# A change to a kernel

A Trainium2 kernel in raw Bass. Each change is traced through the code before it is run; then its result is given, and at the end why.

## The inputs

From the reference program:

~~~python
kernel_name = 'mk_adaln_d1_jaxref_r2_370ba4'
~~~

The reference program's inputs, by name, type and shape:

~~~text
L0_attn_x: float32 [8, 2048, 512]
L0_attn_time_decay: float32 [512]
L0_attn_time_first: float32 [512]
L0_attn_Wk: float32 [512, 512]
L0_attn_Wv: float32 [512, 512]
L0_attn_Wr: float32 [512, 512]
L0_attn_Wo: float32 [512, 512]
L0_attn_ln_gamma: float32 [512]
L0_attn_ln_beta: float32 [512]
L0_ffn_router_w0: float32 [512, 32]
L0_ffn_wg0: float32 [32, 512, 256]
L0_ffn_wu0: float32 [32, 512, 256]
L0_ffn_wd0: float32 [32, 256, 512]
L0_ffn_router_w1: float32 [512, 32]
L0_ffn_wg1: float32 [32, 512, 256]
L0_ffn_wu1: float32 [32, 512, 256]
L0_ffn_wd1: float32 [32, 256, 512]
L0_c: float32 [8, 512]
L0_wmod: float32 [512, 3072]
~~~

## The kernel

This version passes the check below. Parts that the changes do not touch are left out, as marked.

~~~python
from contextlib import ExitStack
import concourse.bass as bass
import concourse.mybir as mybir
P = 128
F32 = mybir.dt.float32
F32R = mybir.dt.float32r
BF16 = mybir.dt.bfloat16
U32 = mybir.dt.uint32
ALU = mybir.AluOpType
ACT = mybir.ActivationFunctionType
AX_X = mybir.AxisListType.X
EPS = 1e-5
TT = 512
TJ = TT // P
BANK = 512
NBANK = 8
CA1, SA, CB1, SB, GA, GBH = range(6)
# ... lines 18 to 20 left out
def wait(eng, sem, value):
    if isinstance(value, int) and value <= 0:
        return
    eng.wait_ge(sem, value)
def gate(eng, *waits):
    waits = [(sem, value if isinstance(value, int) else eng.to_reg(value)) for sem, value in waits]
    if not isinstance(waits[0][1], int):
        eng.wait_ge(waits[0][0], 1)
    for sem, value in waits:
        wait(eng, sem, value)
def cnt(b, s, per, k):
    if isinstance(b, int):
        return (4 * b + s) * per + k
    return b * (4 * per) + (s * per + k)
def dcnt(b, s, k=1):
    q = 16 * k
    if isinstance(b, int):
        return (2 * b + s // 2 + 1) * q
    return b * (2 * q) + (s // 2 + 1) * q
def jobs_of(s):
    first = (0, 4, 7, 10, 14)
    return range(first[s], first[s + 1])
JOBS = 14
SPLITS = 12
def jn(b, j, per, k):
# ... lines 46 to 53 stand in the diff
PARTS = ((0, 2048), (1024, 3072), (4096, 5120))
def build(nc, x, vec, wkvr, wo, rw, wex, cT, wmod, out):
    B, T, C = x.shape
    N = B * T
    KC = C // P
    STEPS = N // TT
    SPB = T // TT
    G, E = 2, rw.shape[1] // 2
    GE = G * E
    H = 256
    WROW = KC * 2 * H + (H // P) * C
    ROWS = GE * N // P
    TILES = 2 * N // P + E
    SLOTS = G * TILES
    COLS = -(-SLOTS // P)
    assert SPB == 4 and KC == 4 and C == BANK and TILES % 8 == 0 and N % P == 0 and E == B * 4
    assert GROUPS * SPB % NBANK == 0 and SPLITS == 3 * 4 and WROW == 3 * 1024
    xf = x.rearrange("b t c -> (b t) c")
    mod_d = nc.dram_tensor("mod_d", (B, 6 * C), F32, kind="Internal").ap()
    h2g_d = nc.dram_tensor("h2g_d", (N + P, 2 * C), F32, kind="Internal").ap()
    list_d = nc.dram_tensor("list_d", ((ROWS + 1) * P, 2), F32, kind="Internal").ap()
    wsp_d = nc.dram_tensor("wsp_d", (GE * P, 2 * WROW), F32, kind="Internal").ap()
    with ExitStack() as whole:
        ident = whole.enter_context(nc.sbuf_tensor("ident", [P, P], F32))
# ... lines 78 to 83 left out
def stage_a(nc, L):
    B, KC, GE, E, G, C = L["B"], L["KC"], L["GE"], L["E"], L["G"], L["C"]
    N, wex, out = L["N"], L["wex"], L["out"]
# ... lines 87 to 89 left out
    R = TJ * G
    with ExitStack() as ctx:
        def sb(name, shape, dt=F32):
            return ctx.enter_context(nc.sbuf_tensor(name, shape, dt))
        def sem(name):
            return nc.alloc_semaphore(name)
        xin = sb("xin", [P, 4, TJ, C])
        hb = sb("hb", [P, TJ, C])
        h2T = sb("h2T", [P, KC, TT])
        xTh = sb("xTh", [P, KC, TT], F32R)
        xTl = sb("xTl", [P, KC, TT], F32R)
        wTh = sb("wTh", [P, 3, KC, C], F32R)
        wTl = sb("wTl", [P, 3, KC, C], F32R)
        woh = sb("woh", [P, KC, C], F32R)
        wol = sb("wol", [P, KC, C], F32R)
        pw = sb("pw", [P, KC, TT])
        gs = sb("gs", [P, KC, 4])
        cs = sb("cs", [P, TT + 1])
        total = sb("total", [P, KC])
        kb = sb("kb", [P, TT])
        sg = sb("sg", [P, 2, TT])
        kv = sb("kv", [P, TT])
        wk = sb("wk", [P, TT])
        aa = sb("aa", [P, 2, TT])
# ... lines 114 to 126 stand in the diff
        nm = sb("nm", [P, R])
        d2 = sb("d2", [P, R])
        e2 = sb("e2", [P, R])
        den = sb("den", [P, R])
        hit = sb("hit", [P, 2, R, E])
        hits = sb("hits", [P, TJ, GE], BF16)
        qq = sb("qq", [P, TJ, GE])
        slf = sb("slf", [P, 2, R])
        mod = sb("mod", [P, 5, C])
        iota = sb("iota", [P, E])
        ones = sb("ones", [P, 1])
        tri = sb("tri", [P, P], BF16)
        oneb = sb("oneb", [P, P], BF16)
        bias = sb("bias", [P, 3, KC])
        tdc = sb("tdc", [P, KC])
        tfc = sb("tfc", [P, KC])
        gmc = sb("gmc", [P, KC])
        btc = sb("btc", [P, KC])
        half = sb("half", [P, TJ])
        stf, mvf, vaf, rsf = sb("stf", [P, TJ, 6]), sb("mvf", [P, TJ, 2]), sb("vaf", [P, TJ]), sb("rsf", [P, TJ])
        nmg = sb("nmg", [P, TJ])
        stg, mvg, vag, rsg = sb("stg", [P, TJ, 6]), sb("mvg", [P, TJ, 2]), sb("vag", [P, TJ]), sb("rsg", [P, TJ])
        stb, mvb, vab, rsb = sb("stb", [P, TJ, 6]), sb("mvb", [P, TJ, 2]), sb("vab", [P, TJ]), sb("rsb", [P, TJ])
        setup(nc, L, locals())
        x_in = [sem(f"x_in{i}") for i in range(4)]
# ... lines 152 to 158 stand in the diff
        logit_done = sem("logit_done")
        frontT_done = sem("frontT_done")
        out_done = sem("out_done")
        rank_done = sem("rank_done")
        k_biased = sem("k_biased")
        r_sig = sem("r_sig")
        s_hi = sem("s_hi")
        h2T_copied = sem("h2T_copied")
        lg_copied = sem("lg_copied")
        x_hi = sem("x_hi")
        stg_hi = sem("stg_hi")
        exped = sem("exped")
        z_ready = sem("z_ready")
        s_ready, s_split = sem("s_ready"), sem("s_split")
        f_rstd, g_rstd, b_rstd = sem("f_rstd"), sem("g_rstd"), sem("b_rstd")
        f_stats, f_aggr, f_var = sem("f_stats"), sem("f_aggr"), sem("f_var")
        h_half, h_ready = sem("h_half"), sem("h_ready")
        g_stats, g_aggr, g_var = sem("g_stats"), sem("g_aggr"), sem("g_var")
        g_nm = sem("g_nm")
        totaled = sem("totaled")
        x_split = sem("x_split")
        kv_ready, carry, wk_ready, scan = sem("kv_ready"), sem("carry"), sem("wk_ready"), sem("scan")
        wkv_ready = sem("wkv_ready")
        x1_ready = sem("x1_ready")
        b_stats, b_aggr, b_var = sem("b_stats"), sem("b_aggr"), sem("b_var")
        h2_half, h2_ready = sem("h2_half"), sem("h2_ready")
        top_max, top_idx = sem("top_max"), sem("top_idx")
        top_kept, idx_f, hit_ready, hits_ready = sem("top_kept"), sem("idx_f"), sem("hit_ready"), sem("hits_ready")
        rank_read, base_moved, at_hit, at_sum = sem("rank_read"), sem("base_moved"), sem("at_hit"), sem("at_sum")
        slot_ready, id_ready, w_ready = sem("slot_ready"), sem("id_ready"), sem("w_ready")
        wo_scaled, stg_lo = sem("wo_scaled"), sem("stg_lo")
# ... lines 190 to 196 left out
        def bank_free(pe, b, s, q):
            at = s * GROUPS + q - NBANK
            while isinstance(b, int) and at > -GROUPS and not worked(4 * b + at // GROUPS, at % GROUPS):
# ... lines 200 to 217 left out
        def _(sp):
            def load_x(b, s):
                row = (b * (4 * TT) + s * TT) if s < 4 else ((b + 1) % B) * (4 * TT) + (s - 4) * TT
                gate(sp, (x1_out, cnt(b, s - 4, 16, 16)), (h2_half, cnt(b, s - 4, 4, 4)))
                sp.dma_start(xin[:, s % 4], xf[bass.ds(row, TT), :].rearrange("(j p) c -> p j c", p=P)
                             ).then_inc(x_in[s % 4], 16)
            def store_x1(b, s):
                wait(sp, x1_ready, cnt(b, s, 4, 4))
                row = b * (4 * TT) + s * TT
                sp.dma_start(out[bass.ds(row, TT), :].rearrange("(j p) c -> p j c", p=P), xin[:, s % 4]
                             ).then_inc(x1_out, 16)
            def store_h2(b, s):
                wait(sp, h2_ready, cnt(b, s, 4, 4))
                row = b * (4 * TT) + s * TT
                sp.dma_start(h2g_d[bass.ds(row, TT), 0:C].rearrange("(j p) c -> p j c", p=P), h2[:]
                             ).then_inc(h2_out, 16)
            def spread_gate(b):
                sp.dma_start(h2g_d[bass.ds(b * (4 * TT), 4 * TT), C:2 * C],
                             mod_d[bass.ds(b, 1), GBH * C:(GBH + 1) * C].to_broadcast([4 * TT, C])
                             ).then_inc(gb_out, 16)
            def load_mod(b, first, n, sem_):
                sp.dma_start(mod[:, first:first + n, :].rearrange("p r c -> p (r c)"),
                             mod_d[bass.ds(b, 1), first * C:(first + n) * C].to_broadcast([P, n * C])
                             ).then_inc(sem_, 16)
            def split_at(b, j):
                e, part = (j - 2) // 3, (j - 2) % 3
                return bass.ds(b * (4 * P) + e * P, P), part
            def stage_out(b, j):
# ... lines 246 to 281 stand in the diff
            load_mod(0, CA1, 2, modf_in)
# ... lines 283 to 288 stand in the diff
            sp.dma_start(list_d[ROWS * P:(ROWS + 1) * P, :].rearrange("n c -> (n c)").unsqueeze(0),
                         pattern[0:1, 0:2 * P]).then_inc(listed, 16)
            zero = hit[:].rearrange("p k r e -> p (k r e)")
            for half in range(2):
                sp.dma_start(h2g_d[N:N + P, half * C:(half + 1) * C], zero).then_inc(zeroed, 16)
            sp.dma_start(out[N:N + P, :], zero).then_inc(zeroed, 16)
            for s in range(4):
                step(0, s, True)
            with sp.Fori(1, B) as b:
                for s in range(4):
                    step(b, s, False)
            store_x1(B, -1)
            store_h2(B, -1)
            stage_out(B - 1, JOBS - 1)
            sp.wait_ge(x1_out, 16 * 4 * B)
            sp.wait_ge(h2_out, 16 * 4 * B)
            sp.wait_ge(gb_out, 16 * B)
            sp.wait_ge(stg_out, 32 * SPLITS * B)
            for par in range(2):
# ... lines 308 to 313 stand in the diff
                nc.tensor.matmul(o, lh, rh, start=first, stop=False)
                nc.tensor.matmul(o, lh, rl, start=False, stop=False)
                return nc.tensor.matmul(o, ll, rh, start=False, stop=last)
            def project(b, s, dc, parts=(0, 1, 2)):
                d = slice(dc * P, (dc + 1) * P)
                for w in parts:
                    q = PROJ[dc][w]
                    bank_free(pe, b, s, q)
                    for k in range(KC):
                        if dc == 0 and w == 0:
                            pe.wait_ge(x_split, cnt(b, s, 4, k + 1))
                        last = split3(bank(s, q), wTh[:, w, k, d], wTl[:, w, k, d],
                                      xTh[:, k, :], xTl[:, k, :], k == 0, k == KC - 1)
                    last.then_inc(proj_done, 1)
            def back(b, s):
                pe.wait_ge(h2_ready, cnt(b, s - 1, 4, 4))
                for k in range(KC):
                    bank_free(pe, b, s, BACKT + k)
                    for j in range(TJ):
                        last = nc.tensor.transpose(bank(s, BACKT + k)[:, j * P:(j + 1) * P],
                                                   h2[:, j, k * P:(k + 1) * P], ident[:])
                    last.then_inc(backT_done, 1)
            def logits(b, s):
# ... lines 337 to 352 left out
            def output(b, s):
                pe.wait_ge(s_split, cnt(b, s - 1, 4, 4))
                if s == 1:
                    pe.wait_ge(stg_lo, jn(b, 1, 1, 1))
# ... lines 357 to 392 left out
                step(0, s, True)
            with pe.Fori(1, B) as b:
                for s in range(4):
                    step(b, s, False)
            output(B, 0)
            ranks(B, 0)
            back(B, 0)
            logits(B, 0)
            ranks(B, 1)
        @block.scalar
        def _(act):
            def chunk_k(b, s, dc):
                act.wait_ge(proj_done, cnt(b, s, 12, 3 * dc + 1))
                wait(act, kv_ready, cnt(b, s, 4, dc))
                nc.scalar.activation(kb[:], bank(s, PROJ[dc][0]), ACT.Identity,
                                     bias=bias[:, 0, dc:dc + 1]).then_inc(k_biased, 1)
            def chunk_r(b, s, dc):
                act.wait_ge(proj_done, cnt(b, s, 12, 3 * dc + 3))
                wait(act, s_split, cnt(b, s, 4, dc - 1))
                nc.scalar.activation(sg[:, dc % 2, :], bank(s, PROJ[dc][2]), ACT.Sigmoid,
                                     bias=bias[:, 2, dc:dc + 1]).then_inc(r_sig, 1)
            def hi(b, s, dc):
                act.wait_ge(s_ready, cnt(b, s, 4, dc + 1))
# ... lines 416 to 435 stand in the diff
                    act.wait_ge(backT_done, cnt(b, s - 1, 4, k + 1))
                    wait(act, logit_done, cnt(b, s - 2, 1, 1))
                    if k == 0 and isinstance(b, int) and b == 0 and s == 1:
                        act.wait_ge(listed, 32)
                    nc.scalar.copy(h2T[:, k, :], bank(s, BACKT + k)).then_inc(h2T_copied, 1)
# ... lines 441 to 446 stand in the diff
                for j in range(TJ):
                    nc.scalar.activation(hb[:, j, :], hb[:, j, :], ACT.Identity,
                                         bias=nmg[:, j:j + 1], scale=rsg[:, j:j + 1]).then_inc(z_ready, 1)
            def front(b, s):
                for k in range(KC):
                    act.wait_ge(frontT_done, cnt(b, s + 1, 4, k + 1))
                    wait(act, proj_done, cnt(b, s, 12, 12))
                    nc.scalar.copy(xTh[:, k, :], bank(s, FRONTT + k)).then_inc(x_hi, 1)
            def step(b, s, first):
                back_too = not (first and s == 0)
# ... lines 457 to 466 stand in the diff
                chunk_k(b, s, 2)
                if back_too:
                    turned(b, s)
                hi(b, s, 1)
                stage_hi(b, jobs[1])
                chunk_r(b, s, 2)
                chunk_k(b, s, 3)
                if back_too:
                    logits(b, s)
                hi(b, s, 2)
                stage_hi(b, jobs[2])
                front(b, s)
                chunk_r(b, s, 3)
                hi(b, s, 3)
                for j in jobs[3:]:
                    stage_hi(b, j)
            normed(0, -1)
            front(0, -1)
            for s in range(4):
                step(0, s, True)
            with act.Fori(1, B) as b:
                for s in range(4):
                    step(b, s, False)
            soften(B, -2)
            turned(B, 0)
            logits(B, 0)
            soften(B, -1)
        @block.gpsimd
        def _(pool):
            def rstd(var_sem, var, per_done, rs, done, b, s):
                pool.wait_ge(var_sem, cnt(b, s, 1, 1))
                wait(pool, per_done, cnt(b, s - 1, 4, 4))
                nc.gpsimd.tensor_tensor(rs[:], var[:], half[:], ALU.pow).then_inc(done, 1)
            def receive(b, s, dc):
                pool.wait_ge(wkv_ready, cnt(b, s, 4, dc + 1))
                pool.wait_ge(r_sig, cnt(b, s, 4, dc + 1))
                nc.gpsimd.tensor_tensor(sg[:, dc % 2, :], sg[:, dc % 2, :], aa[:, dc % 2, :], ALU.mult
                                        ).then_inc(s_ready, 1)
# ... lines 505 to 512 stand in the diff
                pool.wait_ge(stg_hi, jn(b, j, 1, 1))
# ... lines 514 to 521 stand in the diff
                nc.gpsimd.tensor_tensor(sTl[:, dc, :], sg[:, dc % 2, :], sTh[:, dc, :].bitcast(F32),
                                        ALU.subtract).then_inc(s_split, 1)
            def scatter(b, s, first, last):
                if first == 0:
                    if isinstance(b, int) and b == 0 and s == 0:
                        pool.wait_ge(listed, 32)
                    gate(pool, (slot_ready, cnt(b, s, 1, 1)), (w_ready, cnt(b, s, 2, 2)), (id_ready, cnt(b, s, 1, 1)))
                for i in range(first, last):
                    nc.gpsimd.indirect_dma_start(
                        out=list_d, out_offset=bass.IndirectOffsetOnAxis(ap=sidx[:, s % 2, i:i + 1], axis=0),
                        in_=pairs[:, s % 2, i, :], in_offset=None).then_inc(scattered[s % 2], 16)
            def step(b, s, first):
                old = not (first and s < 2)
                jobs = list(jobs_of(s))
                rstd(f_var, vaf, h_ready, rsf, f_rstd, b, s + 1)
# ... lines 537 to 555 stand in the diff
                receive(b, s, 2)
                if old:
                    scatter(b, s - 2, 10, 12)
                lo(b, s, 2)
                stage_lo(b, jobs[2])
                if old:
                    scatter(b, s - 2, 12, 16)
                receive(b, s, 3)
                lo(b, s, 3)
                for j in jobs[3:]:
                    stage_lo(b, j)
            rstd(f_var, vaf, h_ready, rsf, f_rstd, 0, 0)
            rstd(g_var, vag, z_ready, rsg, g_rstd, 0, 0)
            for s in range(4):
                step(0, s, True)
            with pool.Fori(1, B) as b:
                for s in range(4):
                    step(b, s, False)
            rstd(b_var, vab, h2_ready, rsb, b_rstd, B, -1)
            scatter(B, -2, 0, 16)
            scatter(B, -1, 0, 16)
            pool.wait_ge(scattered[0], 2 * B * 16 * 16)
            pool.wait_ge(scattered[1], 2 * B * 16 * 16)
        @block.vector
        def _(dve):
            V = nc.vector
            def norm_front(b, s, part):
                u = s % 4
                if part == 0:
                    dve.wait_ge(x_in[u], 16 * (b + s // 4 + 1) if isinstance(b, int) else b * 16 + (s // 4 + 1) * 16)
# ... lines 586 to 588 left out
                    for j in range(TJ):
                        gate(dve, (f_stats, cnt(b, s, 4, j + 1)),
# ... lines 591 to 594 left out
                    V.tensor_scalar(vaf[:], mvf[:, :, 1], EPS, None, ALU.add).then_inc(f_var, 1)
                elif part == 1:
                    if s % 4 == 0:
                        row = b + s // 4
                        dve.wait_ge(modf_in, 16 * (row + 1) if isinstance(b, int) else b * 16 + (s // 4 + 1) * 16)
                    wait(dve, frontT_done, cnt(b, s - 1, 4, 4))
                    for j in range(TJ):
                        V.scalar_tensor_tensor(out=hb[:, j, :], in0=xin[:, u, j, :], scalar=mvf[:, j, 0:1],
                                               in1=mod[:, CA1, :], op0=ALU.subtract, op1=ALU.mult).then_inc(h_half, 1)
                elif part == 2:
                    dve.wait_ge(f_rstd, cnt(b, s, 1, 1))
                    for j in range(TJ):
                        dve.wait_ge(h_half, cnt(b, s, 4, j + 1))
                        V.scalar_tensor_tensor(out=hb[:, j, :], in0=hb[:, j, :], scalar=rsf[:, j:j + 1],
                                               in1=mod[:, SA, :], op0=ALU.mult, op1=ALU.add).then_inc(h_ready, 1)
                    for j in range(TJ):
                        dve.wait_ge(h_ready, cnt(b, s, 4, j + 1))
                        wait(dve, g_aggr, cnt(b, s - 1, 4, 4))
                        V.bn_stats(stg[:, j, :], hb[:, j, :]).then_inc(g_stats, 1)
                    for j in range(TJ):
                        gate(dve, (g_stats, cnt(b, s, 4, j + 1)),
# ... lines 616 to 619 left out
                    V.tensor_scalar(vag[:], mvg[:, :, 1], EPS, None, ALU.add).then_inc(g_var, 1)
# ... lines 621 to 625 left out
            def split_x(b, s):
                for k in range(KC):
                    dve.wait_ge(x_hi, cnt(b, s + 1, 4, k + 1))
                    V.tensor_tensor(xTl[:, k, :], bank(s, FRONTT + k), xTh[:, k, :].bitcast(F32),
                                    ALU.subtract).then_inc(x_split, 1)
            def chunk(b, s, dc):
# ... lines 632 to 635 left out
                V.scalar_tensor_tensor(out=kv[:], in0=bank(s, PROJ[dc][1]), scalar=bias[:, 1, dc:dc + 1],
                                       in1=kb[:], op0=ALU.add, op1=ALU.mult).then_inc(kv_ready, 1)
# ... lines 638 to 649 left out
                V.tensor_tensor_scan(cs[:, 1:TT + 1], ones[:, 0:1].to_broadcast([P, TT]), wk[:],
                                     cs[:, 0:1], ALU.mult, ALU.add).then_inc(scan, 1)
# ... lines 652 to 654 left out
                V.scalar_tensor_tensor(out=aa[:, u, :], in0=kv[:], scalar=tfc[:, dc:dc + 1],
                                       in1=cs[:, 0:TT], op0=ALU.mult, op1=ALU.add).then_inc(wkv_ready, 1)
            def residual(b, s):
                u = s % 4
                for j in range(TJ):
                    dve.wait_ge(out_done, cnt(b, s, 4, j + 1))
                    V.tensor_tensor(xin[:, u, j, :], bank(s + 1, OUTP + j), xin[:, u, j, :],
                                    ALU.add).then_inc(x1_ready, 1)
# ... lines 663 to 665 left out
                for j in range(TJ):
                    gate(dve, (b_stats, cnt(b, s, 4, j + 1)),
# ... lines 668 to 671 left out
                V.tensor_scalar(vab[:], mvb[:, :, 1], EPS, None, ALU.add).then_inc(b_var, 1)
            def modulate(b, s):
                if s == 0:
                    dve.wait_ge(modb_in, (b + 1) * 16 if isinstance(b, int) else b * 16 + 16)
                wait(dve, h2_out, cnt(b, s - 1, 16, 16))
                wait(dve, backT_done, cnt(b, s - 1, 4, 4))
                for j in range(TJ):
                    V.scalar_tensor_tensor(out=h2[:, j, :], in0=xin[:, s % 4, j, :], scalar=mvb[:, j, 0:1],
                                           in1=mod[:, CB1, :], op0=ALU.subtract, op1=ALU.mult).then_inc(h2_half, 1)
                dve.wait_ge(b_rstd, cnt(b, s, 1, 1))
                for j in range(TJ):
                    dve.wait_ge(h2_half, cnt(b, s, 4, j + 1))
                    V.scalar_tensor_tensor(out=h2[:, j, :], in0=h2[:, j, :], scalar=rsb[:, j:j + 1],
                                           in1=mod[:, SB, :], op0=ALU.mult, op1=ALU.add).then_inc(h2_ready, 1)
            def topk(b, s):
                for r in range(R):
                    if r == 0:
                        gate(dve, (lg_copied, cnt(b, s, 1, 1)),
                             (top_idx, cnt(b, s - 1, 8, 8)), (top_kept, cnt(b, s - 1, 2, 2)))
                    V.max(m8[:, r, :], lgt[:, r, :]).then_inc(top_max, 1)
                for r in range(R):
                    gate(dve, (top_max, cnt(b, s, 8, r + 1)), (idx_f, cnt(b, s - 1, 1, 1)))
                    V.max_index(i8[:, r, :], m8[:, r, :], lgt[:, r, :]).then_inc(top_idx, 1)
                wait(dve, exped, cnt(b, s - 1, 9, 9))
                V.tensor_scalar(nm[:], m8[:, :, 0], -1.0, None, ALU.mult).then_inc(top_kept, 1)
                V.tensor_tensor(d2[:], m8[:, :, 1], m8[:, :, 0], ALU.subtract).then_inc(top_kept, 1)
                dve.wait_ge(top_idx, cnt(b, s, 8, 8))
                wait(dve, hit_ready, cnt(b, s - 1, 1, 1))
                V.tensor_copy(ixf[:], i8[:, :, 0:2]).then_inc(idx_f, 1)
                dve.wait_ge(idx_f, cnt(b, s, 1, 1))
                wait(dve, at_sum, cnt(b, s - 1, 1, 1))
                if isinstance(b, int) and b == 0 and s == 0:
                    dve.wait_ge(zeroed, 48)
                V.tensor_tensor(hit[:], iota[:].unsqueeze(1).unsqueeze(1).to_broadcast([P, 2, R, E]),
                                ixf[:].rearrange("p r k -> p k r").unsqueeze(3).to_broadcast([P, 2, R, E]),
                                ALU.is_equal).then_inc(hit_ready, 1)
                dve.wait_ge(hit_ready, cnt(b, s, 1, 1))
                wait(dve, rank_done, cnt(b, s - 1, 1, 1))
                V.tensor_tensor(hits[:].rearrange("p j e -> p (j e)"), hit[:, 0].rearrange("p r e -> p (r e)"),
                                hit[:, 1].rearrange("p r e -> p (r e)"), ALU.add).then_inc(hits_ready, 1)
            def place(b, s):
                u = s % 2
                o = bank(s + 2, RANK)
                dve.wait_ge(rank_done, cnt(b, s, 1, 1))
                wait(dve, base_moved, cnt(b, s - 1, 1, 1))
                wait(dve, at_hit, cnt(b, s - 1, 1, 1))
                V.tensor_tensor(qq[:], o[:, 0:TJ * GE].rearrange("p (j e) -> p j e", j=TJ),
                                base[:].unsqueeze(1).to_broadcast([P, TJ, GE]), ALU.add).then_inc(rank_read, 1)
                dve.wait_ge(rank_read, cnt(b, s, 1, 1))
                V.tensor_tensor(base[:], o[:, TJ * GE:(TJ + 1) * GE], base[:], ALU.add).then_inc(base_moved, 1)
                dve.wait_ge(base_moved, cnt(b, s, 1, 1))
# ... lines 723 to 735 stand in the diff
                dve.wait_ge(at_sum, cnt(b, s, 1, 1))
                V.tensor_copy(sidx[:, u, :].rearrange("p (r k) -> p k r", k=2), slf[:]).then_inc(slot_ready, 1)
            def step(b, s, first):
                norm_front(b, s + 1, 1)
                if not (first and s < 2):
                    topk(b, s - 2)
                chunk(b, s, 0)
                norm_front(b, s + 1, 2)
                if not (first and s == 0):
                    residual(b, s - 1)
                norm_front(b, s + 1, 3)
                if not (first and s < 2):
                    place(b, s - 2)
                if not (first and s == 0):
                    modulate(b, s - 1)
                chunk(b, s, 1)
                chunk(b, s, 2)
                norm_front(b, s + 2, 0)
                chunk(b, s, 3)
                split_x(b, s)
            for part in range(4):
                norm_front(0, 0, part)
            split_x(0, -1)
            norm_front(0, 1, 0)
# ... lines 760 to 770 left out
def setup(nc, L, A):
    B, KC, C, E, GE = L["B"], L["KC"], L["C"], L["E"], L["GE"]
    ps, ident = L["ps"], L["ident"]
    names = ("xin", "hb", "wTh", "wTl", "pw", "gs", "kb", "kv", "wk", "h2", "rws", "iota", "ones", "tri",
             "oneb", "bias", "tdc", "tfc", "gmc", "btc", "half", "hit", "h2T", "pairs", "mod", "aa", "sg")
    (xin, hb, wTh, wTl, pw, gs, kb, kv, wk, h2, rws, iota, ones, tri,
     oneb, bias, tdc, tfc, gmc, btc, half, hit, h2T, pairs, mod, aa, sg) = (A[n] for n in names)
# ... lines 778 to 784 left out
    ORDER = (SA, CA1, GA, SB, CB1, GBH)
    with ExitStack() as ctx:
        def sem(name):
            return nc.alloc_semaphore(name)
# ... lines 789 to 816 left out
        def _(pool):
# ... lines 818 to 822 left out
            g.memset(half[:], -0.5)
            g.memset(hit[:], 0.0)
# ... lines 825 to 834 left out
            g.iota(iota[:], [[1, E]], base=0, channel_multiplier=0, allow_small_or_imprecise_dtypes=True)
# ... lines 836 to 841 left out
        def _(act):
# ... lines 843 to 846 left out
            for w in range(3):
                act.wait_ge(scaled, KC * (w + 1))
                nc.scalar.copy(wTh[:, w], raw[w]).then_inc(hi, 1)
# ... lines 850 to 869 left out
        def _(dve):
# ... lines 871 to 884 left out
            V.tensor_copy(bias[:].rearrange("p w k -> p (w k)"), ps[:, 6, 0:3 * KC])
            for w in range(3):
                dve.wait_ge(hi, w + 1)
                V.tensor_tensor(wTl[:, w], raw[w], wTh[:, w].bitcast(F32), ALU.subtract)
# ... lines 889 to 901 left out
            for i, r in enumerate(ORDER):
# ... lines 903 to 906 left out
                elif r in (CA1, CB1):
                    V.tensor_scalar(mrow[i], p, 1.0, None, ALU.add).then_inc(row_done, 1)
                else:
# ... lines 910 to 914 left out
                    V.scalar_tensor_tensor(out=mrow[i], in0=sign, scalar=-1.0, in1=size, op0=ALU.add,
                                           op1=ALU.mult).then_inc(row_done, 1)
                    dve.wait_ge(row_done, i + 1)
def stage_c(nc, L):
    KC, C, H, N, E, GE, G, B = L["KC"], L["C"], L["H"], L["N"], L["E"], L["GE"], L["G"], L["B"]
    ROWS, TILES, SLOTS, COLS = L["ROWS"], L["TILES"], L["SLOTS"], L["COLS"]
    ps, ident, base, first_entry = L["ps"], L["ident"], L["base"], L["first_entry"]
    h2g_d, list_d, wsp_d, wex, out = L["h2g_d"], L["list_d"], L["wsp_d"], L["wex"][1], L["out"]
# ... lines 923 to 928 left out
    with ExitStack() as ctx:
        def sb(name, shape, dt=F32):
            return ctx.enter_context(nc.sbuf_tensor(f"c_{name}", shape, dt))
        def sem(name):
            return ctx.enter_context(nc.semaphore(f"c_{name}"))
# ... lines 934 to 974 left out
        x_hi, x_lo, silu, h_ready, h_hi, h_lo = (sem(n) for n in ("x_hi", "x_lo", "silu", "h_ready", "h_hi", "h_lo"))
        wc_ready, y_ready, added = sem("wc_ready"), sem("y_ready"), sem("added")
        stg_in, stg_hi, stg_lo, stg_out = sem("stg_in"), sem("stg_hi"), sem("stg_lo"), sem("stg_out")
        def cp(it, s, k=1):
# ... lines 979 to 981 left out
        def job(it, k, per=1):
# ... lines 983 to 985 left out
        def _(sp):
            def expert(n):
                return sp.value_load(eord[0:1, bass.ds(n, 1)], min_val=0, max_val=GE - 1)
            def weights(it, s):
# ... lines 990 to 993 left out
                if isinstance(n, int) and n < W:
# ... lines 995 to 997 left out
                for sem_, used, a, z in loads:
                    gate(sp, (used, cp(it, s - W)))
# ... lines 1000 to 1004 left out
            def split_in(it, k):
                rows = bass.ds(it * P, P)
                wait(sp, stg_out, job(it, k - 1, 32))
                sp.dma_start(stg[:], wex[rows, k * 1024:(k + 1) * 1024]).then_inc(stg_in, 16)
            def split_out(it, k):
                rows = bass.ds(it * P + E * P, P)
                sp.wait_ge(stg_lo, job(it, k))
                for col, tile in zip(PARTS[k], (sgh[:].bitcast(F32), stg[:])):
                    sp.dma_start(wsp_d[rows, col:col + 1024], tile).then_inc(stg_out, 16)
# ... lines 1014 to 1022 left out
            with sp.Fori(1, E) as it:
                turn(it, True)
            sp.wait_ge(stg_out, E * 3 * 32)
            with sp.Fori(E, NIT) as it:
# ... lines 1027 to 1031 left out
        def _(pool):
# ... lines 1033 to 1046 left out
            for n in range(SLOTS):
# ... lines 1048 to 1050 left out
                nc.gpsimd.indirect_dma_start(
                    out=out, out_offset=bass.IndirectOffsetOnAxis(ap=idx[:, n:n + 1], axis=0),
                    in_=yo[:, n % 4, :], in_offset=None, compute_op=ALU.add).then_inc(added, 16)
# ... lines 1054 to 1057 left out
        def _(pe):
# ... lines 1059 to 1070 left out
            def gate_up(it, s):
# ... lines 1072 to 1074 left out
                wait(pe, h_ready, cp(it, s - 2))
# ... lines 1076 to 1079 left out
            def turn_h(it, s):
                v = s % 2
                pe.wait_ge(h_ready, cp(it, s))
# ... lines 1083 to 1120 left out
        def _(act):
            def swish(it, s):
                act.wait_ge(gu_done, cp(it, s))
                wait(act, h_ready, cp(it, s - 2))
                nc.scalar.activation(sil[:, s % 2, :], ps[:, s % 2, 0:H], ACT.Silu).then_inc(silu, 1)
            def xhi(it, s):
                act.wait_ge(xT_done, cp(it, s))
                wait(act, gu_done, cp(it, s - 2))
                nc.scalar.copy(xh[:, s % 2].rearrange("p k t -> p (k t)"), ps[:, 4 + s % 2, :]).then_inc(x_hi, 1)
            def hhi(it, s):
                act.wait_ge(hT_done, cp(it, s))
                wait(act, y_done, cp(it, s - 2))
                nc.scalar.copy(hTh[:, s % 2].rearrange("p q t -> p (q t)"), ps[:, 2 + s % 2, 0:H]).then_inc(h_hi, 1)
            def weight(it, s):
                wait(act, y_ready, cp(it, s - 4))
                nc.scalar.copy(wc[:, s % 4:s % 4 + 1], ws[:, bass.ds(it * 8 + s, 1)]).then_inc(wc_ready, 1)
            def stage_hi(it, k):
                act.wait_ge(stg_in, job(it, k, 16))
                nc.scalar.copy(sgh[:], stg[:]).then_inc(stg_hi, 1)
# ... lines 1140 to 1152 left out
            with act.Fori(1, E) as it:
                turn(it, splitting=True)
            with act.Fori(E, NIT - 1) as it:
# ... lines 1156 to 1158 left out
        def _(dve):
# ... lines 1160 to 1165 left out
            def find_lists():
                V.memset(ones[:], 1.0)
                link(V.tensor_tensor(tiles[:], base[:], first_entry[:], ALU.subtract))
                link(V.tensor_scalar(tiles[:], tiles[:], P - 1.0, None, ALU.add))
# ... lines 1170 to 1175 left out
                for g in range(G):
                    last = V.tensor_tensor_scan(cum[:, g * E:(g + 1) * E], ones[:, 0:1].to_broadcast([P, E]),
                                                tiles[:, g * E:(g + 1) * E], start[:, g:g + 1], ALU.mult, ALU.add)
# ... lines 1179 to 1181 left out
                V.tensor_scalar(lim[:], sgrp[:], 1.0 * E, E - 1.0, ALU.mult, ALU.add)
                link(V.tensor_tensor(loc[:], slot[:], sg288[:], ALU.subtract))
# ... lines 1184 to 1186 left out
                link(V.tensor_tensor(deep[:], deep[:], sg288[:], ALU.add))
                link(V.scalar_tensor_tensor(out=place[:], in0=lane[:], scalar=1.0 * PER, in1=deep[:],
                                            op0=ALU.mult, op1=ALU.add))
                cumb = cum[:].unsqueeze(1).to_broadcast([P, COLS, GE])
                link(V.tensor_tensor(past[:], cumb, place[:].unsqueeze(2).to_broadcast([P, COLS, GE]), ALU.is_le))
                V.tensor_reduce(eidx[:], past[:], AX_X, ALU.add)
                link(V.tensor_tensor(ended[:], past[:], cumb, ALU.mult))
                link(V.tensor_reduce(began[:], ended[:], AX_X, ALU.max))
                V.tensor_tensor(over[:], eidx[:], lim[:], ALU.is_gt)
                link(V.tensor_tensor(began[:], began[:], sg288[:], ALU.max))
                link(V.tensor_tensor(began[:], place[:], began[:], ALU.subtract))
                link(V.scalar_tensor_tensor(out=row[:], in0=eidx[:], scalar=1.0 * (N // P), in1=began[:],
                                            op0=ALU.mult, op1=ALU.add))
                link(V.scalar_tensor_tensor(out=row[:], in0=over[:], scalar=2.0 * ROWS, in1=row[:],
                                            op0=ALU.mult, op1=ALU.add))
# ... lines 1202 to 1213 left out
            def hidden(it, s):
# ... lines 1215 to 1217 left out
                V.tensor_tensor(hh[:, v, :], ps[:, v, H:2 * H], sil[:, v, :], ALU.mult).then_inc(h_ready, 1)
            def xlo(it, s):
                dve.wait_ge(x_hi, cp(it, s))
                V.tensor_tensor(xl[:, s % 2].rearrange("p k t -> p (k t)"), ps[:, 4 + s % 2, :],
                                xh[:, s % 2].rearrange("p k t -> p (k t)").bitcast(F32), ALU.subtract).then_inc(x_lo, 1)
            def hlo(it, s):
                dve.wait_ge(h_hi, cp(it, s))
                V.tensor_tensor(hTl[:, s % 2].rearrange("p q t -> p (q t)"), ps[:, 2 + s % 2, 0:H],
                                hTh[:, s % 2].rearrange("p q t -> p (q t)").bitcast(F32), ALU.subtract).then_inc(h_lo, 1)
# ... lines 1227 to 1232 left out
            def stage_lo(it, k):
                dve.wait_ge(stg_hi, job(it, k))
                V.tensor_tensor(stg[:].bitcast(F32R), stg[:], sgh[:].bitcast(F32), ALU.subtract).then_inc(stg_lo, 1)
            def turn(it, first=False, splitting=False, final=False):
                for s in range(8):
# ... lines 1238 to 1243 left out
                    if splitting and s in (0, 3, 6):
                        stage_lo(it, s // 3)
# ... lines 1246 to 1250 left out
            with dve.Fori(1, E) as it:
                turn(it, splitting=True)
            with dve.Fori(E, NIT - 1) as it:
# ... lines 1254 to 1256 left out
def kernel(**inputs):
# ... lines 1258 to 1262 left out
    E, C, H = a["L0_ffn_wg0"].shape
    KC, HC = C // P, H // P
    def experts(i):
        wg, wu = (a[f"L0_ffn_{n}{i}"].reshape(E, KC, P, H) for n in ("wg", "wu"))
        gu = np.stack([wg, wu], axis=3).transpose(0, 2, 1, 3, 4).reshape(E * P, KC * 2 * H)
        wd = a[f"L0_ffn_wd{i}"].reshape(E, HC, P, C).transpose(0, 2, 1, 3).reshape(E * P, HC * C)
# ... lines 1269 to 1290 left out
~~~

## The check

Each version is built for the chip and then run in the instruction-level simulator with its race detector on. The run must end, and the outputs must be finite and agree with the reference within bounds. A version can fail by a data race, a semaphore race, a deadlock, NaN or inf, wrong values, a read of memory that it has not written, or a refusal by the build. The simulator fills memory that was never written with NaN and refuses most reads of bytes that still belong to an earlier tile.

## Change 1, to the kernel above

~~~diff
--- before.py
+++ after.py
@@ -46,8 +46,12 @@
     if isinstance(b, int):
         return (b * JOBS + j) * per + k
     return b * (JOBS * per) + (j * per + k)
+def jin(b, j):
+    if isinstance(b, int):
+        return (b * (JOBS // 2) + j // 2 + 1) * 16
+    return b * (JOBS // 2 * 16) + (j // 2 + 1) * 16
 def jout(b, j):
-    done = max(j - 2, 0)
+    done = j if j < 0 else max(j - 2, 0)
     if isinstance(b, int):
         return (b * SPLITS + done) * 32
     return b * (SPLITS * 32) + done * 32
@@ -114,13 +118,12 @@
         sTh = sb("sTh", [P, KC, TT], F32R)
         sTl = sb("sTl", [P, KC, TT], F32R)
         h2 = sb("h2", [P, TJ, C])
-        sraw = sb("sraw", [P, 1024])
+        sraw = sb("sraw", [P, 2, 1024])
         shigh = sb("shigh", [P, 1024], F32R)
         sidx = sb("sidx", [P, 2, R * 2], U32)
         pairs = sb("pairs", [P, 2, R * 2, 2])
         rws = sb("rws", [P, KC, GE])
         lgt = sb("lgt", [P, R, E])
-        ex = sb("ex", [P, R, E])
         m8 = sb("m8", [P, R, 8])
         i8 = sb("i8", [P, R, 8], U32)
         ixf = sb("ixf", [P, R, 2])
@@ -152,7 +155,7 @@
         x1_out, h2_out, gb_out = sem("x1_out"), sem("h2_out"), sem("gb_out")
         modf_in, modb_in, ga_in = sem("modf_in"), sem("modb_in"), sem("ga_in")
         listed, zeroed = sem("listed"), sem("zeroed")
-        stg_in, stg_out = sem("stg_in"), sem("stg_out")
+        stg_in, stg_out = [sem("stg_in0"), sem("stg_in1")], sem("stg_out")
         scattered = [sem("scattered0"), sem("scattered1")]
         proj_done = sem("proj_done")
         backT_done = sem("backT_done")
@@ -246,36 +249,46 @@
                 wait(sp, stg_lo, jn(b, j, 1, 1))
                 if j >= 2:
                     rows, part = split_at(b, j)
-                    for col, tile in zip(PARTS[part], (shigh[:].bitcast(F32), sraw[:])):
+                    for col, tile in zip(PARTS[part], (shigh[:].bitcast(F32), sraw[:, j % 2])):
                         sp.dma_start(wsp_d[rows, col:col + 1024], tile).then_inc(stg_out, 16)
-            def stage_in(b, j, first):
-                if not (first and j == 0):
-                    stage_out(b - 1 if j == 0 else b, (j - 1) % JOBS)
-                    wait(sp, stg_out, jout(b, j))
+            def stage_in(b, j):
+                if j >= JOBS:
+                    b, j = b + 1, j - JOBS
+                gate(sp, (stg_lo, jn(b, j - 2, 1, 1)), (stg_out, jout(b, j - 1)))
+                u = j % 2
                 if j < 2:
                     src = L["wo"][j * 2 * P:(j + 1) * 2 * P, :].rearrange("(k p) d -> p k d", p=P)
-                    sp.dma_start(sraw[:].rearrange("p (k d) -> p k d", k=2), src).then_inc(stg_in, 16)
+                    sp.dma_start(sraw[:, u].rearrange("p (k d) -> p k d", k=2), src).then_inc(stg_in[u], 16)
                 else:
                     rows, part = split_at(b, j)
-                    sp.dma_start(sraw[:], wex[0][rows, part * 1024:(part + 1) * 1024]).then_inc(stg_in, 16)
+                    sp.dma_start(sraw[:, u], wex[0][rows, part * 1024:(part + 1) * 1024]).then_inc(stg_in[u], 16)
             def step(b, s, first):
                 jobs = list(jobs_of(s))
-                if s == 0 and not first:
-                    load_mod(b, GA, 1, ga_in)
-                stage_in(b, jobs[0], first)
+                def stored(j):
+                    if not (first and j == 0):
+                        stage_out(b - 1 if j == 0 else b, (j - 1) % JOBS)
+                def loaded(j):
+                    if not (first and j == 0):
+                        stage_in(b, j + 1)
+                stored(jobs[0])
                 load_x(b, s + 2)
+                loaded(jobs[0])
                 if s == 2:
-                    wait(sp, h_ready, cnt(b, 3, 4, 4))
+                    gate(sp, (wo_scaled, 2 * b + 2), (h_ready, cnt(b, 3, 4, 4)))
                     load_mod((b + 1) % B, CA1, 2, modf_in)
-                stage_in(b, jobs[1], first)
+                    load_mod((b + 1) % B, GA, 1, ga_in)
+                stored(jobs[1])
                 if not (first and s == 0):
                     store_x1(b, s - 1)
+                loaded(jobs[1])
+                if not (first and s == 0):
                     store_h2(b, s - 1)
                 if s == 0 and not first:
                     wait(sp, h2_ready, cnt(b, -1, 4, 4))
                     load_mod(b, CB1, 2, modb_in)
                 for j in jobs[2:]:
-                    stage_in(b, j, first)
+                    stored(j)
+                    loaded(j)
                 if s == 3:
                     spread_gate(b)
             load_x(0, 0)
@@ -283,6 +296,8 @@
             load_x(0, 1)
             load_mod(0, CB1, 2, modb_in)
             load_mod(0, GA, 1, ga_in)
+            stage_in(0, 0)
+            stage_in(0, 1)
             rows = list_d[0:ROWS * P, :].rearrange("(p a n) c -> p a (n c)", p=P, n=8 * P)
             pattern = h2T[:].rearrange("p k t -> p (k t)")
             sp.dma_start(rows, pattern.unsqueeze(1).to_broadcast([P, ROWS // (8 * P), 8 * P * 2])).then_inc(listed, 16)
@@ -308,6 +323,9 @@
                 sp.wait_ge(x_in[par], 16 * (B + 1))
                 sp.wait_ge(x_in[2 + par], 16 * B)
             sp.wait_ge(modf_in, 16 * (B + 1))
+            sp.wait_ge(ga_in, 16 * (B + 1))
+            sp.wait_ge(stg_in[0], 16 * (JOBS // 2 * B + 1))
+            sp.wait_ge(stg_in[1], 16 * (JOBS // 2 * B))
         @block.tensor
         def _(pe):
             def split3(o, lh, ll, rh, rl, first, last):
@@ -416,20 +434,22 @@
                 wait(act, out_done, cnt(b, s - 1, 4, 4))
                 nc.scalar.copy(sTh[:, dc, :], sg[:, dc % 2, :]).then_inc(s_hi, 1)
             def stage_hi(b, j):
-                act.wait_ge(stg_in, jn(b, j, 16, 16))
+                act.wait_ge(stg_in[j % 2], jin(b, j))
                 if j < 2:
                     act.wait_ge(wo_scaled, 2 * b + (j + 1))
                     wait(act, out_done, cnt(b, -1, 4, 4))
                     dst = woh[:, 2 * j:2 * j + 2, :].rearrange("p k d -> p (k d)")
                 else:
+                    wait(act, stg_out, jout(b, j))
                     dst = shigh[:]
-                nc.scalar.copy(dst, sraw[:]).then_inc(stg_hi, 1)
+                nc.scalar.copy(dst, sraw[:, j % 2]).then_inc(stg_hi, 1)
             def soften(b, s):
                 act.wait_ge(top_kept, cnt(b, s, 2, 2))
+                act.wait_ge(top_idx, cnt(b, s, 8, 8))
                 wait(act, w_ready, cnt(b, s - 1, 2, 2))
                 nc.scalar.activation(e2[:], d2[:], ACT.Exp).then_inc(exped, 1)
                 for r in range(R):
-                    nc.scalar.activation(ex[:, r, :], lgt[:, r, :], ACT.Exp, bias=nm[:, r:r + 1],
+                    nc.scalar.activation(lgt[:, r, :], lgt[:, r, :], ACT.Exp, bias=nm[:, r:r + 1],
                                          accum_out=den[:, r:r + 1]).then_inc(exped, 1)
             def turned(b, s):
                 for k in range(KC):
@@ -441,6 +461,7 @@
             def logits(b, s):
                 act.wait_ge(logit_done, cnt(b, s - 1, 1, 1))
                 wait(act, top_idx, cnt(b, s - 2, 8, 8))
+                wait(act, exped, cnt(b, s - 2, 9, 9))
                 nc.scalar.copy(lgt[:].rearrange("p r e -> p (r e)"), bank(s, LOGIT)[:, 0:R * E]).then_inc(lg_copied, 1)
             def normed(b, s):
                 act.wait_ge(g_nm, cnt(b, s + 1, 1, 1))
@@ -457,10 +478,10 @@
                 jobs = list(jobs_of(s))
                 chunk_k(b, s, 0)
                 chunk_r(b, s, 0)
+                if not (first and s < 2):
+                    soften(b, s - 2)
                 hi(b, s, 0)
                 normed(b, s)
-                if not (first and s < 2):
-                    soften(b, s - 2)
                 chunk_k(b, s, 1)
                 stage_hi(b, jobs[0])
                 chunk_r(b, s, 1)
@@ -505,8 +526,8 @@
             def scale_wo(b, j):
                 if j == 0:
                     pool.wait_ge(ga_in, (b + 1) * 16 if isinstance(b, int) else b * 16 + 16)
-                pool.wait_ge(stg_in, jn(b, j, 16, 16))
-                half = sraw[:].rearrange("p (k d) -> p k d", k=2)
+                pool.wait_ge(stg_in[j % 2], jin(b, j))
+                half = sraw[:, j].rearrange("p (k d) -> p k d", k=2)
                 nc.gpsimd.tensor_tensor(half, half, mod[:, GA:GA + 1, :].to_broadcast([P, 2, C]),
                                         ALU.mult).then_inc(wo_scaled, 1)
             def stage_lo(b, j):
@@ -514,8 +535,8 @@
                 if j < 2:
                     dst, high = (t[:, 2 * j:2 * j + 2, :].rearrange("p k d -> p (k d)") for t in (wol, woh))
                 else:
-                    dst, high = sraw[:].bitcast(F32R), shigh[:]
-                nc.gpsimd.tensor_tensor(dst, sraw[:], high.bitcast(F32), ALU.subtract).then_inc(stg_lo, 1)
+                    dst, high = sraw[:, j % 2].bitcast(F32R), shigh[:]
+                nc.gpsimd.tensor_tensor(dst, sraw[:, j % 2], high.bitcast(F32), ALU.subtract).then_inc(stg_lo, 1)
             def lo(b, s, dc):
                 pool.wait_ge(s_hi, cnt(b, s, 4, dc + 1))
                 wait(pool, out_done, cnt(b, s - 1, 4, 4))
@@ -537,19 +558,19 @@
                 if s == 0:
                     scale_wo(b, 0)
                 receive(b, s, 0)
+                if s == 0:
+                    scale_wo(b, 1)
                 lo(b, s, 0)
                 rstd(g_var, vag, z_ready, rsg, g_rstd, b, s + 1)
                 if not (first and s == 0):
                     rstd(b_var, vab, h2_ready, rsb, b_rstd, b, s - 1)
+                stage_lo(b, jobs[0])
                 if old:
                     scatter(b, s - 2, 0, 5)
-                stage_lo(b, jobs[0])
                 receive(b, s, 1)
                 if old:
                     scatter(b, s - 2, 5, 7)
                 lo(b, s, 1)
-                if s == 0:
-                    scale_wo(b, 1)
                 if old:
                     scatter(b, s - 2, 7, 10)
                 stage_lo(b, jobs[1])
@@ -723,13 +744,13 @@
                 V.tensor_tensor(hit[:].rearrange("p k r e -> p k (r e)"), hit[:].rearrange("p k r e -> p k (r e)"),
                                 qq[:].rearrange("p j e -> p (j e)").unsqueeze(1).to_broadcast([P, 2, R * E]),
                                 ALU.mult).then_inc(at_hit, 1)
+                dve.wait_ge(at_hit, cnt(b, s, 1, 1))
+                wait(dve, slot_ready, cnt(b, s - 1, 1, 1))
+                V.tensor_reduce(slf[:], hit[:], AX_X, ALU.add).then_inc(at_sum, 1)
                 dve.wait_ge(exped, cnt(b, s, 9, 9))
                 wait(dve, scattered[u], dcnt(b, s - 2, 16))
                 wv = pairs[:, u, :, 1].rearrange("p (r k) -> p r k", k=2)
                 V.reciprocal(wv[:, :, 0], den[:]).then_inc(w_ready, 1)
-                dve.wait_ge(at_hit, cnt(b, s, 1, 1))
-                wait(dve, slot_ready, cnt(b, s - 1, 1, 1))
-                V.tensor_reduce(slf[:], hit[:], AX_X, ALU.add).then_inc(at_sum, 1)
                 dve.wait_ge(w_ready, cnt(b, s, 2, 1))
                 V.tensor_tensor(wv[:, :, 1], e2[:], wv[:, :, 0], ALU.mult).then_inc(w_ready, 1)
                 V.tensor_scalar(pairs[:, u, :, 0], pairs[:, u, :, 0], 2.0 * TT, None, ALU.add).then_inc(id_ready, 1)
~~~

### Trace

1. Hunks in order.
- `jin` is new; `jout` now allows a negative `j`.
- `sraw` becomes `[P, 2, 1024]`; `ex` is removed.
- `stg_in` becomes two semaphores.
- SP: `stage_out` and `stage_in` use slot `j % 2`; store and load are split into `stored`/`loaded`; the GA load moves to step 2; two preloads and three tail waits are added.
- ACT: `stage_hi` waits on `stg_out`; `soften` writes into `lgt`, waits on `top_idx`, and runs before `hi(b, s, 0)`; `logits` waits on `exped`.
- Pool: `scale_wo(b, 1)` and `stage_lo(b, jobs[0])` move earlier.
- DVE `place`: the `slf` reduction moves ahead of the `exped` wait.

2. Load counts. Preamble: `stage_in(0, 0)` gates on `jn(0,-2,1,1)` = -1 and `jout(0,-1)` = -32; `stage_in(0, 1)` on 0 and 0. All are skipped, as these are the first uses. In step (0,0), `loaded(0)` does nothing; `loaded(1)` loads job 2 into slot 0 after `stg_lo` >= 1. Job 4 needs `stg_lo` >= 3 and `jout(0,3)` = 32, which is job 2's two stores, issued by `stored(3)`. Last job: `loaded(13)` becomes `(b+1, 0)`, needing `stg_lo` 14b+13 (job 12) and `stg_out` (12b+11)*32, which covers job 12's store, issued by `stored(13)`. Job (b,1) needs 12b*32, covering job 13. Every reload of a slot follows both its last Pool access and its store.

3. Can different increments meet a `stg_in` wait? Each semaphore serves one slot. Job j+2 is issued only after `stg_lo` of j, which follows ACT's wait for j. Per batch each slot gets 7 loads, and `jin(b,j)` = (7b + j//2 + 1)*16: job 13 of batch 0 gives 112 on slot 1, job 0 of batch 1 gives 128 on slot 0. The tail wants 7B+1 and 7B loads. The extra `(B, 0)` load reads `wo[0:256]`, in bounds, and the tail waits for it. On `stg_out`, SP at `stage_in(j+1)` waits for everything issued so far, so a newer DMA cannot fill the count.

4. `shigh` is still single. ACT for job j >= 2 has `wait(act, stg_out, jout(b, j))`: job 2 waits for 12b splits, job 3 for one more. `stage_out` follows `stg_lo`, so Pool's read of `shigh` is covered too. Job j's own store cannot satisfy the wait, since it needs `stg_lo` of j.

5. Does that ACT wait close a cycle? Step 2, job 8: job 7's store is `stored(8)`, behind SP's gate on `h_ready` cnt(b,3,4,4). DVE makes that in `norm_front(b, 3, 2)`, early in step 2, while ACT reaches job 8 only after `turned` and `hi 1`. Job 9's wait needs `stored(9)`, after `store_h2(b, 1)`; that is `modulate` before DVE's `chunk 1`, and depends on no later stage job. Job 13 needs `stored(13)`, which needs `stg_lo` of 12, and Pool does 12 before 13. No cycle in the printed order.

6. Pool `scale_wo(b, 1)` before `lo(b, 0, 0)`: job (b,1) is issued by SP after `stage_out(b-1, 13)` and `load_x(b, 2)`. The latter waits for `cnt(b,-2,...)` values, made by step (b-1,3). None needs Pool's step (b,0). For b = 0 the preload serves. `half` is `[P, 2, 512]` against `[P, 2, C]`, with `j` 0 or 1.

7. `stage_lo(b, jobs[0])` before the scatter: it needs ACT past `normed` and `chunk_k 1`. `normed` needs `g_nm`, behind `g_rstd`, which Pool issues just above; `chunk_k 1` needs DVE's chunk 0. PE's bank waits are partly left out; DVE's `place` needs `exped`, now issued earlier, and no Pool scatter of this step. `wol` is guarded by `stg_hi`, behind `out_done` cnt(b,-1,4,4).

8. GA reload at step 2: `gate(sp, (wo_scaled, 2 * b + 2), ...)` puts both readers of row GA before the write. `ga_in` reaches 16(b+2) for batch b+1, as `scale_wo` expects; the total is 16(B+1), which the tail waits for. One GA load is in flight at a time.

9. In-place softmax. DVE reads `lgt` in `max` and `max_index`; `soften` now waits for `top_idx` cnt(b,s,8,8), so all these reads have finished. The next write is `logits(b, s)`, for step s-1; its added `exped` cnt(b,s-2,9,9) covers the in-place writes. `nm` and `d2` are rewritten only behind `exped`. The tail `soften(B,-2)`, `logits(B,0)`, `soften(B,-1)` keeps that order. Only `den` is consumed by printed lines; no printed line still names `ex`.

10. Moved `soften`: it needs `topk(s-2)` at the head of DVE's step s and `w_ready` of s-3 from the previous step. `topk` needs `lg_copied` from ACT's previous step. Nothing after `soften` in ACT's step is required.

11. `place`: `slf` still has its `at_hit` and `slot_ready` waits before it. The `scattered[u]` wait stays before the writes of `pairs` and `sidx`.

12. Space: 16E = 512 gives E = 32, so `ex` was 1024 bytes and `sraw` adds 4096. Stage A per partition: `xin` 32768; `hb`, `h2T`, `xTh`, `xTl` 32768; `wTh`, `wTl` 49152; `woh`, `wol`, `pw` 24576; `gs`, `cs`, `total` 2132; `kb`, `sg`, `kv`, `wk`, `aa` 14336; `sTh`, `sTl`, `h2` 24576; `sraw`, `shigh` 12288. That is 192596. The small tensors from `sidx` to `slf` add 6784, `mod` 10240, and the rest 1252: 210872. `ident` adds 512, `base` and `first_entry` probably 512: about 211900. The Trainium skill gives about 208 KiB usable after the DMA scratch, 212992. About 1 KiB remains for padding and whatever the left-out lines of the outer scope and `setup` allocate. With `ex` kept, the sum would be about 212900. It fits on the printed lines, narrowly.

13. Operands: GpSimd still touches only SBUF; ACT and DVE forms keep their shapes. Does the DMA row rule hold? Yes, `sraw[:, u]` is 1024 contiguous floats per partition, inside its row.

14. Weighing: the riskiest new access is ACT's in-place write of `lgt`, closed by `act.wait_ge(top_idx, cnt(b, s, 8, 8))` and the `exped` wait in `logits`. The slot reuse is closed by the gate in `stage_in`. What remains is the narrow space total and unseen PE order. The forecast is a pass.

Verdict before the run: it passes the check (chance of passing: 83 in 100).

### Result

The version passed the check.

## Why change 1 passed

A near version failed with a semaphore race:

~~~text
SemaphoreRace: Pool (I-4265) waits for semaphore $133 stg_in >= 16, which can be met by SP (I-330) (incremented it to 16) and also by SP (I-331) (incremented it to 32): on hardware the wait may pass after either.
~~~

From that version to this one (the hunks that bear on the fault; one other is left out):

~~~diff
--- before.py
+++ after.py
@@ -47,4 +47,8 @@
         return (b * JOBS + j) * per + k
     return b * (JOBS * per) + (j * per + k)
+def jin(b, j):
+    if isinstance(b, int):
+        return (b * (JOBS // 2) + j // 2 + 1) * 16
+    return b * (JOBS // 2 * 16) + (j // 2 + 1) * 16
 def jout(b, j):
     done = j if j < 0 else max(j - 2, 0)
@@ -152,5 +156,5 @@
         modf_in, modb_in, ga_in = sem("modf_in"), sem("modb_in"), sem("ga_in")
         listed, zeroed = sem("listed"), sem("zeroed")
-        stg_in, stg_out = sem("stg_in"), sem("stg_out")
+        stg_in, stg_out = [sem("stg_in0"), sem("stg_in1")], sem("stg_out")
         scattered = [sem("scattered0"), sem("scattered1")]
         proj_done = sem("proj_done")
@@ -251,13 +255,12 @@
                 if j >= JOBS:
                     b, j = b + 1, j - JOBS
-                wait(sp, stg_lo, jn(b, j - 2, 1, 1))
-                wait(sp, stg_out, jout(b, j - 1))
+                gate(sp, (stg_lo, jn(b, j - 2, 1, 1)), (stg_out, jout(b, j - 1)))
                 u = j % 2
                 if j < 2:
                     src = L["wo"][j * 2 * P:(j + 1) * 2 * P, :].rearrange("(k p) d -> p k d", p=P)
-                    sp.dma_start(sraw[:, u].rearrange("p (k d) -> p k d", k=2), src).then_inc(stg_in, 16)
+                    sp.dma_start(sraw[:, u].rearrange("p (k d) -> p k d", k=2), src).then_inc(stg_in[u], 16)
                 else:
                     rows, part = split_at(b, j)
-                    sp.dma_start(sraw[:, u], wex[0][rows, part * 1024:(part + 1) * 1024]).then_inc(stg_in, 16)
+                    sp.dma_start(sraw[:, u], wex[0][rows, part * 1024:(part + 1) * 1024]).then_inc(stg_in[u], 16)
             def step(b, s, first):
                 jobs = list(jobs_of(s))
@@ -323,5 +325,6 @@
             sp.wait_ge(modf_in, 16 * (B + 1))
             sp.wait_ge(ga_in, 16 * (B + 1))
-            sp.wait_ge(stg_in, 16 * (JOBS * B + 1))
+            sp.wait_ge(stg_in[0], 16 * (JOBS // 2 * B + 1))
+            sp.wait_ge(stg_in[1], 16 * (JOBS // 2 * B))
         @block.tensor
         def _(pe):
@@ -432,5 +435,5 @@
                 nc.scalar.copy(sTh[:, dc, :], sg[:, dc % 2, :]).then_inc(s_hi, 1)
             def stage_hi(b, j):
-                act.wait_ge(stg_in, jn(b, j, 16, 16))
+                act.wait_ge(stg_in[j % 2], jin(b, j))
                 if j < 2:
                     act.wait_ge(wo_scaled, 2 * b + (j + 1))
@@ -524,5 +527,5 @@
                 if j == 0:
                     pool.wait_ge(ga_in, (b + 1) * 16 if isinstance(b, int) else b * 16 + 16)
-                pool.wait_ge(stg_in, jn(b, j, 16, 16))
+                pool.wait_ge(stg_in[j % 2], jin(b, j))
                 half = sraw[:, j].rearrange("p (k d) -> p k d", k=2)
                 nc.gpsimd.tensor_tensor(half, half, mod[:, GA:GA + 1, :].to_broadcast([P, 2, C]),
~~~

The double buffer could most easily have broken at `stg_in`. The preamble issues `stage_in(0, 0)` and `stage_in(0, 1)` with every gate skipped, so two loads are in flight at once.

In the near version both incremented one `stg_in`. The message has Pool waiting for `stg_in >= 16`, which SP's I-330 or I-331 could meet. Likely those are the two preloads and the waiter is `scale_wo(0, 0)`; the message does not name the source lines.

The passing version has `stg_in[u]`, and `scale_wo` and `stage_hi` wait on `stg_in[j % 2]` for `jin(b, j)`: 16 for job 0 on slot 0, 16 for job 1 on slot 1. On one slot, job j+2's load is gated by `stg_lo` of j. That Pool instruction follows ACT's wait, through `stg_hi`, and for jobs 0 and 1 also Pool's own wait in `scale_wo`, so at most one unconsumed load per semaphore is outstanding.

The old kernel kept one `stg_in` safe because `stage_in` first called `stage_out`, which waits `stg_lo` of the previous job.

The rule comes from the message and from the Trainium skill's DMA page: two DMAs in flight that share a semaphore can fill each other's count, so a load that a wait does not count needs its own semaphore, unless it is ordered after that wait or after the loads that the wait counts. By that page the near version could read stale data on a chip; not run.

The trace in hindsight. Step 3 decided it: one semaphore per slot, with job j+2 held behind `stg_lo` of j. It names only ACT's wait; Pool's, the one in the message, is covered by the same gate.

Step 12 is false in "the rest 1252": the listed tensors sum to 1268, so "210872" should be 210888. With `ident` and the guessed 512 that gives 211912, still about 900 under about 212,800.

Step 9, "Only `den` is consumed by printed lines", is false of `soften`: `e2` is read too, in `V.tensor_tensor(wv[:, :, 1], e2[:], wv[:, :, 0], ALU.mult)`. The in-place result in `lgt` is not.

Step 12's outer allocations were a guess, and step 7's PE bank waits were left out. The pass settles that the build fits and that the checked run does not deadlock.

To carry over. When a single staging buffer becomes two slots with loads issued ahead, check that each in-flight DMA has its own semaphore or is ordered, for each wait that does not count it, after that wait or after the increments that the wait counts, that each waiter's count is recomputed per slot, and that the reload gate follows every engine's wait on that slot.
